# A change to a kernel

A Trainium2 kernel in raw Bass. Each change is traced through the code before it is run; then its result is given, and at the end why.

## The inputs

From the reference program:

~~~python
kernel_name = 'mk_vit_tower_cls_d2_tok_img1024_r4_d2a70d'
~~~

The reference program's inputs, by name, type and shape:

~~~text
x: float32 [32, 3, 84, 84]
cls_tok: float32 [1, 1, 256]
L0_tok_W: float32 [768, 256]
L0_attn_Wq: float32 [256, 256]
L0_attn_bq: float32 [256]
L0_attn_Wk: float32 [256, 256]
L0_attn_bk: float32 [256]
L0_attn_Wv: float32 [256, 256]
L0_attn_bv: float32 [256]
L0_attn_Wo: float32 [256, 256]
L0_attn_bo: float32 [256]
L0_ffn_ln_scale: float32 [256]
L0_ffn_ln_bias: float32 [256]
L0_ffn_attn_w: float32 [256, 256]
L0_ffn_attn_b: float32 [256]
L0_ffn_gate_w: float32 [8, 256]
L0_ffn_w1: float32 [8, 256, 1024]
L0_ffn_b1: float32 [8, 1024]
L0_ffn_w2: float32 [8, 1024, 256]
L0_ffn_b2: float32 [8, 256]
L0_ffn_next_w: float32 [256, 256]
L0_ffn_next_b: float32 [256]
L1_attn_mask: int32 [4, 512]
L1_attn_Wq: float32 [256, 256]
L1_attn_bq: float32 [256]
L1_attn_Wk: float32 [256, 256]
L1_attn_bk: float32 [256]
L1_attn_Wv: float32 [256, 256]
L1_attn_bv: float32 [256]
L1_attn_Wo: float32 [256, 256]
L1_attn_bo: float32 [256]
L1_ffn_gate_w: float32 [256, 32]
L1_ffn_shared_gate_w: float32 [256, 512]
L1_ffn_shared_up_w: float32 [256, 512]
L1_ffn_shared_down_w: float32 [512, 256]
L1_ffn_routed_gate_w: float32 [32, 256, 512]
L1_ffn_routed_up_w: float32 [32, 256, 512]
L1_ffn_routed_down_w: float32 [32, 512, 256]
~~~

## The kernel

This version passes the check below. Parts that the changes do not touch are left out, as marked.

~~~python
from contextlib import ExitStack
import numpy as np
import concourse.bass as bass
from concourse import mybir
F32 = mybir.dt.float32
BF16 = mybir.dt.bfloat16
I32 = mybir.dt.int32
ALU = mybir.AluOpType
ACT = mybir.ActivationFunctionType
AX = mybir.AxisListType
IMAGES, POSITIONS, D = 32, 26, 256
TOKENS = IMAGES * POSITIONS
GROUPS = 8
GT = TOKENS // GROUPS
GI = IMAGES // GROUPS
DC = D // 128
FC = 6
HIDDEN = 1024
HC = HIDDEN // 128
INNER = 512
IC = INNER // 128
EXPERTS = 32
HEADS, HD = 16, 16
HPAD = 32
EPS = 1e-5
HALF = TOKENS // 2
PT = 4 * IMAGES
PTILES = 7
STRIP = 32
LANES = 128 // STRIP
MAX_STRIPS = (TOKENS - EXPERTS) // STRIP + EXPERTS
MAX_QUADS = -(-MAX_STRIPS // LANES)
STILL = 7
WINDOW_PARTS = (0, 1, 3)
SORTED = (MAX_QUADS + 1) * 128
SLOTS = 8
TURNS = EXPERTS // SLOTS
THIRD = DC * INNER
SLOT = 2 * DC * INNER + IC * D
FEEDS = (EXPERTS - SLOTS - 1) // 2
SPILLS = STILL + 1
YBUFS = 4
LAST = (STILL - 1) % 2
ROUND = float(2 ** 23)
XROW = D + 1
IN_TABLE = "VectorE bounds each entry when it makes the table"
BQ0, BK0, LNS, LNB, AB, BQ1, BK1, B2, B1 = 0, 2, 4, 6, 8, 10, 12, 14, 30
EVEN, ODD = B1 + GROUPS * HC, B1 + GROUPS * HC + 1
NBCOL = ODD + 1
BV0, BO0, NXB, BV1, BO1 = range(5)
FEED = 3
T_QUAD = FEED * EXPERTS
QUAD = LANES + 1
NTABLE = T_QUAD + 16 * QUAD
T_MORE, T_FEEDS = NTABLE, NTABLE + 1
BASE = SLOTS * SLOT
LANE = 3 * THIRD
HOLD = BASE + LANES * LANE
ARENA = HOLD + IC * TOKENS + SLOT
C_IOTA = 0
C_K = C_IOTA + EXPERTS
C_QUAD = C_K + 1
C_RING = C_QUAD + MAX_QUADS
C_FEED = C_RING + TURNS
C_POS = C_FEED + FEEDS
C_ID = C_POS + 1
C_SPILL = C_ID + GROUPS
C_SPILL1 = C_SPILL + SPILLS
NROUTE = C_SPILL1 + SPILLS
def tower(nc, patches, cls, tokw, w0, wx, w1a, w1o, gate, shared, experts0, experts1, bcol, brow,
          ident_in, masks_in, tri_in, route_in, out):
    sorted_x = nc.dram_tensor("sorted_x", (SORTED, XROW), F32, kind="Internal").ap()
    with ExitStack() as ctx:
        def sb(name, shape, dt=F32):
            return ctx.enter_context(nc.sbuf_tensor(name, shape, dt))
        def sem(name):
            return ctx.enter_context(nc.semaphore(name))
        arena = sb("arena", [128, ARENA])
        at = [4 * 4096]
        def carve(n):
            at[0] += n
            return arena[:, at[0] - n:at[0]]
# ... lines 83 to 85 left out
        PLACE = (2, 3, 0, 1)
# ... lines 87 to 91 left out
        at[0] = BASE
# ... lines 93 to 124 left out
        S = arena[:, HOLD:HOLD + IC * TOKENS].rearrange("p (a n) -> p a n", a=2)
# ... lines 126 to 135 left out
        var = sb("var", [GT, 1])
        rstd = sb("rstd", [GT, 1])
        mhalf = sb("mhalf", [GT, 1])
        cols5 = carve(5 * DC * GT).rearrange("p (a c t) -> p a c t", a=5, c=DC)
        nT, n2T, xaT, eoT, x2T = (cols5[:, i, :, :] for i in range(5))
# ... lines 141 to 158 left out
        P = [ctx.enter_context(nc.psum_tensor(f"P{i}", [128, 512], F32)) for i in range(8)]
        names = ("consts ident_in cls_in pat_in tokw_in w0_in wx_in w1_in gate_in shared_in bias_in brow_in route_in tri_in "
# ... lines 161 to 169 left out
                 "l_xt_done l_xT_ready l_gate_done l_up_done l_sgate_ready l_hw_ready l_ht_done l_hT_ready l_dn_done l_y_ready "
                 "aim_ready l_aimed l_aim_ready l_added l_gatew_in l_upw_in l_prev_ready l_turn stored").split()
        s = {n: sem(n) for n in names}
        ring_in = [sem(f"ring_in{i}") for i in range(4)]
# ... lines 174 to 179 left out
        def gcol(g):
            return slice(g * GT, (g + 1) * GT)
        def bank(b, *shape):
            n = int(np.prod(shape))
            if len(shape) == 1:
                return P[b][:, 0:n]
            return P[b][:, 0:n].rearrange("p (a n) -> p a n", a=shape[0])
        def ptile(i):
            n = min(PT, TOKENS - i * PT)
            return slice(i * PT, i * PT + n), n
        def lagged(steps, stages):
            for t in range(steps):
                for stage, lag in stages:
                    if 0 <= t - lag < GROUPS:
                        stage(t - lag)
        def more_quads(engine):
            return engine.value_load(table[0:1, T_MORE:T_MORE + 1], min_val=1, max_val=MAX_QUADS - STILL)
        def weights_of(engine, q):
            at = q * QUAD + T_QUAD
            row = table[0:1, at:at + QUAD] if isinstance(q, int) else table[0:1, bass.ds(at, QUAD)]
            _, found = nc.values_load_multi_w_load_instructions(row, engines=[engine.engine], min_val=0, max_val=(SLOTS - 1) * SLOT,
                                                                skip_runtime_bounds_check_because=IN_TABLE)
            return nc.s_assert_within(found[LANES], 1, EXPERTS + 1), found[0:LANES]
        def third(where, n):
            return feeds_s[:, bass.ds(where + n * THIRD, THIRD)]
        def gate_of(u):
            return lanes[:, PLACE[u], 0:THIRD]
        def up_of(u):
            return lanes[:, PLACE[u], THIRD:2 * THIRD]
        def down_of(u, parity):
            return odd_down[u] if parity else lanes[:, PLACE[u], 2 * THIRD:LANE]
# ... lines 211 to 242 left out
            def early(e):
                sp.dma_start(feeds_s[:, e * SLOT:(e + 1) * SLOT], experts1[e]).then_inc(lane_in[e % 2], 16)
# ... lines 245 to 257 left out
            def entry(n):
                row = table[0:1, FEED * n:FEED * (n + 1)] if isinstance(n, int) else table[0:1, bass.ds(n * FEED, FEED)]
                _, (e, at, free) = nc.values_load_multi_w_load_instructions(row, engines=[sp.engine], min_val=0, max_val=(SLOTS - 1) * SLOT,
                                                                              skip_runtime_bounds_check_because=IN_TABLE)
                e = nc.s_assert_within(e, 0, EXPERTS - 1, skip_runtime_bounds_check_because=IN_TABLE)
                return e, at, nc.s_assert_within(free, 1, MAX_QUADS + 1)
            def feed(of, lane):
                e, at, free = of
                sp.wait_ge(s["copied_dve"], free)
                sp.wait_ge(s["copied_act"], free)
                sp.dma_start(feeds_s[:, bass.ds(at, SLOT)], experts1[bass.ds(e, 1)].rearrange("e p n -> (e p) n")).then_inc(lane_in[lane], 16)
            def window(i):
                q, end = (WINDOW_PARTS + (STILL,))[i:i + 2]
                sp.dma_start(xw[:, q:end, :], sorted_x[q * 128:end * 128, :].rearrange("(r p) c -> p r c", p=128)).then_inc(windows_in[i], 16)
# ... lines 272 to 289 left out
        def _(pe):
            mm = nc.tensor.matmul
            def rows(b, lhs, rhs, chunks, col=0):
                for c in range(chunks):
                    a = lhs(c)
                    last = mm(P[b][0:a.shape[1], col:col + D], a, rhs(c), start=(c == 0), stop=(c == chunks - 1))
                return last
            def tok(g):
                if g % 2 == 0:
                    pe.wait_ge(pat_in[g // 2], 16)
                if g >= 2:
                    pe.wait_ge(s["h0_ready"], g - 1)
                rows(g % 2, lambda c: pat[:, g, c * GT:(c + 1) * GT], lambda c: tokw_s[:, c, :], FC).then_inc(s["tok_done"], 1)
            def trA(g):
                if g == 0:
                    pe.wait_ge(s["ident_in"], 16)
                pe.wait_ge(s["n_ready"], g + 1)
                if g >= 2:
                    pe.wait_ge(s["xA_ready"], g - 1)
                for c in range(DC):
                    last = nc.tensor.transpose(bank(2 + g % 2, DC, GT)[:, c, :], xr[:, g % 2, c * 128:(c + 1) * 128], ident[0:GT, 0:GT])
                last.then_inc(s["trA_done"], 1)
# ... lines 312 to 330 left out
            def att(i):
                if i >= PTILES:
                    return
                cols, n = ptile(i)
                if i >= 2:
                    pe.wait_ge(s["att_ready"], i - 1)
                for c in range(DC):
                    last = mm(P[6 + i % 2][0:n, 0:n], kT[:, c, cols], qT[:, c, cols], start=(c == 0), stop=(c == DC - 1))
                last.then_inc(s["att_done"], 1)
            def att_v(i):
                if i >= PTILES:
                    return
                cols, n = ptile(i)
                pe.wait_ge(s["att_ready"], i + 1)
                pe.wait_ge(s["v0_ready"], i + 1)
                if i >= 2:
                    pe.wait_ge(s["oT_ready"], i - 1)
                for c in range(DC):
                    last = mm(bank(i % 2, DC, PT)[:, c, 0:n], vrow[0:n, i, c * 128:(c + 1) * 128], attA[0:n, i % 2, 0:n],
                              start=True, stop=True)
                last.then_inc(s["oT_done"], 1)
            lagged(GROUPS + 1, [(att, 0), (att_v, 1)])
            def wo(g):
                if g == 0:
                    pe.wait_ge(s["oT_ready"], PTILES)
                if g >= 3:
                    pe.wait_ge(s["x2T_ready"], g - 2)
                elif g >= 1:
                    pe.wait_ge(s["wo_read"], g)
                rows(0, lambda c: oT[:, c, gcol(g)], lambda c: w0_s[:, 3, c, :], DC).then_inc(s["wo_done"], 1)
            def tr1(g):
                pe.wait_ge(s["n_ready"], GROUPS + 2 * g + 2)
                if g >= 1:
                    pe.wait_ge(s["n2T_ready"], g)
                    pe.wait_ge(s["nT_ready"], g)
                for a, src in ((0, xr), (2, xr2)):
                    for c in range(DC):
                        last = nc.tensor.transpose(bank(1, 4, GT)[:, a + c, :], src[:, g % 2, c * 128:(c + 1) * 128], ident[0:GT, 0:GT])
                last.then_inc(s["tr1_done"], 1)
            def xa(g):
                pe.wait_ge(s["n2T_ready"], g + 1)
                if g >= 1:
                    pe.wait_ge(s["xaT_ready"], g)
                for m in range(DC):
                    for c in range(DC):
                        last = mm(bank(2, DC, GT)[:, m, :], wx_s[:, 0, c, m * 128:(m + 1) * 128], n2T[:, c, :],
                                  start=(c == 0), stop=(c == DC - 1))
                last.then_inc(s["xa_done"], 1)
            def up(g):
                pe.wait_ge(ring_in[g % 4], 16 * (g // 4 + 1))
                pe.wait_ge(s["xaT_ready"], g + 1)
                w = ring[:, g % 4, 0:DC * HIDDEN].rearrange("p (c n) -> p c n", c=DC)
                for m in range(HC):
                    if g >= 1 and m % 4 == 0:
                        pe.wait_ge(s["gelu_done"], HC * (g - 1) + m + 4)
                    for c in range(DC):
                        last = mm(bank(3 + m // 4, 4, GT)[:, m % 4, :], w[:, c, m * 128:(m + 1) * 128], xaT[:, c, :],
                                  start=(c == 0), stop=(c == DC - 1))
                    if m % 4 == 3:
                        last.then_inc(s["up_done"], 1)
            def down(g):
                if g >= 1:
                    pe.wait_ge(s["nx_sum"], g)
                w = ring[:, g % 4, DC * HIDDEN:].rearrange("p (c n) -> p c n", c=HC)
                pe.wait_ge(s["gelu_done"], HC * (g + 1))
                for m in range(DC):
                    for c in range(HC):
                        last = mm(P[5][:, m * GT:(m + 1) * GT], w[:, c, m * 128:(m + 1) * 128], fhT[:, c, :],
                                  start=(c == 0), stop=(c == HC - 1))
                last.then_inc(s["down_done"], 1)
            def nx(g):
                pe.wait_ge(s["eoT_ready"], g + 1)
                rows(5, lambda c: eoT[:, c, :], lambda c: wx_s[:, 1, c, :], DC, col=256).then_inc(s["nx_done"], 1)
            def tr2(g):
                pe.wait_ge(s["x2_ready"], g + 1)
                pe.wait_ge(s["wo_read"], min(g + 3, GROUPS))
                for c in range(DC):
                    last = nc.tensor.transpose(P[0][:, 256 + c * GT:256 + (c + 1) * GT], x2[:, g % 2, c * 128:(c + 1) * 128], ident[0:GT, 0:GT])
                last.then_inc(s["tr2_done"], 1)
            def qk1(g):
                pe.wait_ge(s["x2T_ready"], g + 1)
                if g == 0:
                    pe.wait_ge(s["w1_in"], 32)
                else:
                    pe.wait_ge(s["z1_ready"], g)
                for w in range(2):
                    for m in range(DC):
                        for c in range(DC):
                            last = mm(bank(6, 4, GT)[:, 2 * w + m, :], w1_s[:, w, c, m * 128:(m + 1) * 128], x2T[:, c, :],
                                      start=(c == 0), stop=(c == DC - 1))
                last.then_inc(s["qk1_done"], 1)
            def v1(g):
                if g >= 1:
                    pe.wait_ge(s["v1_ready"], g)
                rows(7, lambda c: x2T[:, c, :], lambda c: w1_s[:, 2, c, :], DC).then_inc(s["v1_done"], 1)
# ... lines 426 to 458 left out
            def den(g):
                pe.wait_ge(s["qz_ready"], g + 1)
                if g >= 1:
                    pe.wait_ge(s["spr_ready"], g)
                for c in range(DC):
                    last = mm(P[5][0:GT, c * HEADS // DC:(c + 1) * HEADS // DC], qz[:, c, :],
                              masks[:, bass.ds(128 + 2 * GT, HEADS // DC, HD)], start=True, stop=True)
                last.then_inc(s["den_done"], 1)
            def spread(g):
                pe.wait_ge(s["rexp_ready"], g + 1)
                for c in range(DC):
                    last = nc.tensor.transpose(P[5][:, 32 + c * GT:32 + (c + 1) * GT], rexp[:, c * 128:(c + 1) * 128], ident[0:GT, 0:GT])
                last.then_inc(s["spread_done"], 1)
            def wo1(g):
                pe.wait_ge(s["val_ready"], g + 1)
                if g >= 1:
                    pe.wait_ge(s["h0_ready"], 2 * GROUPS + g)
                rows(6, lambda c: valT[:, c, :], lambda c: w1o_s[:, c, :], DC).then_inc(s["wo1_done"], 1)
            def tr3(g):
                pe.wait_ge(s["x3_ready"], g + 1)
                if g >= 1:
                    pe.wait_ge(s["x3T_ready"], g)
                for c in range(DC):
                    last = nc.tensor.transpose(bank(7, DC, GT)[:, c, :], vrow[0:GT, g, c * 128:(c + 1) * 128], ident[0:GT, 0:GT])
                last.then_inc(s["tr3_done"], 1)
            def logits(g):
                if g == 0:
                    pe.wait_ge(s["gate_in"], 16)
                pe.wait_ge(s["x3T_ready"], g + 1)
                for c in range(DC):
                    last = mm(P[7][0:GT, DC * GT + g * EXPERTS:DC * GT + (g + 1) * EXPERTS], x3T[:, c, gcol(g)], gate_s[:, c, :],
                              start=(c == 0), stop=(c == DC - 1))
                last.then_inc(s["lg_done"], 1)
            def shared_up(n):
                m, half = n // 2, n % 2
                if n == 0:
                    pe.wait_ge(s["shared_in"], 16)
                if n >= 2:
                    pe.wait_ge(s["hid_ready"], n - 1)
                for b, w in ((n % 2, sgw), (2 + n % 2, suw)):
                    for c in range(DC):
                        last = mm(bank(b, HALF), w[:, c, m * 128:(m + 1) * 128], x3T[:, c, half * HALF:(half + 1) * HALF],
                                  start=(c == 0), stop=(c == DC - 1))
                last.then_inc(s["sg_done"], 1)
            def shared_first(g):
                if g == GROUPS - 1:
                    shared_up(0)
# ... lines 506 to 533 left out
            def xt(slot):
                for c in range(DC):
                    last = nc.tensor.transpose(bank(4, DC, 128)[:, c, :], xw[:, slot, c * 128:(c + 1) * 128], ident[:, :])
                return last
            def strips(b, weights):
                for c in range(DC):
                    for u in range(LANES):
                        part = slice(STRIP * u, STRIP * (u + 1))
                        last = mm(P[b][part, :], xT[:, c, part], weights(u)[:, c * INNER:(c + 1) * INNER],
                                  start=(c == 0), stop=(c == DC - 1), tile_position=(0, STRIP * u))
                return last
            def ht():
                for c in range(IC):
                    last = nc.tensor.transpose(bank(1, IC, 128)[:, c, :], hw[:, c * 128:(c + 1) * 128], ident[:, :])
                return last
            def down_strips(parity):
                for c in range(IC):
                    for u in range(LANES):
                        part = slice(STRIP * u, STRIP * (u + 1))
                        last = mm(P[3][part, 0:D], hT[:, c * 128 + STRIP * u:c * 128 + STRIP * (u + 1)],
                                  down_of(u, parity)[:, c * D:(c + 1) * D],
                                  start=(c == 0), stop=(c == IC - 1), tile_position=(0, STRIP * u))
                return last
            def shared_down(g):
                if g % (GROUPS // 2) == 0:
                    pe.wait_ge(s["hid_ready"], 2 * IC - 1 if g == 0 else 2 * IC)
                if g >= 2:
                    pe.wait_ge(s["h_final"], g - 1)
                rows(6 + g % 2, lambda c: hidT[:, c, gcol(g)], lambda c: sdw[:, c, :], IC).then_inc(s["sd_done"], 1)
            shared_down(0)
            pe.wait_ge(s["table_ready"], 1)
            def window_here(q):
                if q in WINDOW_PARTS:
                    pe.wait_ge(windows_in[WINDOW_PARTS.index(q)], 16)
            def next_xt(q):
                window_here(q)
                if q >= 1:
                    pe.wait_ge(s["xT_ready"], q)
                xt(q).then_inc(s["xt_done"], 1)
            more = more_quads(pe)
            next_xt(0)
            for q in range(STILL):
# ... lines 576 to 601 left out
            pe.wait_ge(s["y_ready"], STILL - 1)
            pe.wait_ge(s["l_added"], 16)
            with pe.Fori(0, more) as i:
                pe.wait_ge(l_window_in, 16 * (i + 1))
                xt(STILL).then_inc(s["l_xt_done"], 1)
# ... lines 607 to 619 left out
            for n in ("copied_dve", "copied_act"):
                pe.wait_ge(s[n], more + (STILL + 1))
            pe.wait_ge(s["l_y_ready"], more + 1)
            down_strips(LAST).then_inc(s["dn_done"], 1)
        @block.scalar
        def _(act):
            A = nc.scalar.activation
# ... lines 627 to 663 left out
            def gelu_up(g):
                if g >= 1:
                    act.wait_ge(s["down_done"], g)
                for m in range(HC):
                    if m % 4 == 0:
                        act.wait_ge(s["up_done"], 2 * g + m // 4 + 1)
                    A(fhT[:, m, :], bank(3 + m // 4, 4, GT)[:, m % 4, :], ACT.Gelu, bias=bcol_s[:, B1 + HC * g + m:B1 + HC * g + m + 1])\
                        .then_inc(s["gelu_done"], 1)
            def gelu_nx(g):
                act.wait_ge(s["nx_sum"], g + 1)
                A(nxr[:, :], nxr[:, :], ACT.Gelu).then_inc(s["nx_gelu"], 1)
            def x2_evac(g):
                act.wait_ge(s["tr2_done"], g + 1)
                if g >= 1:
                    act.wait_ge(s["v1_done"], g)
                A(x2T[:, :, :].rearrange("p c t -> p (c t)"), P[0][:, 256:256 + DC * GT], ACT.Copy).then_inc(s["x2T_ready"], 1)
            lagged(GROUPS + 3, [(nT_evac, 1), (x2_evac, 3), (gelu_nx, 2), (gelu_up, 1)])
            def exp1(g):
                act.wait_ge(s["m1_ready"], g + 1)
                A(kE[:, :, gcol(g)], kE[:, :, gcol(g)], ACT.Exp)
                A(kO[:, :, gcol(g)], kO[:, :, gcol(g)], ACT.Exp).then_inc(s["exp1_done"], 1)
            def k_evac(g):
                act.wait_ge(s["q1_ready"], g + 1)
                for dst, m in ((kE, EVEN), (kO, ODD)):
                    A(dst[:, :, gcol(g)], kz[:, :, gcol(g)], ACT.Copy, scale=bcol_s[:, m:m + 1]).then_inc(s["k1_ready"], 1)
            def expand(g):
                act.wait_ge(s["rden_ready"], g + 1)
                if g >= 1:
                    act.wait_ge(s["spread_done"], g)
                A(rexp.rearrange("p (h m) -> p h m", m=HD), rden.unsqueeze(2).to_broadcast([GT, HEADS, HD]), ACT.Copy).then_inc(s["rexp_ready"], 1)
            def spread_evac(g):
                act.wait_ge(s["spread_done"], g + 1)
                if g >= 1:
                    act.wait_ge(s["val_ready"], g)
                A(spr, P[5][:, 32:32 + DC * GT].rearrange("p (c t) -> p c t", c=DC), ACT.Copy).then_inc(s["spr_ready"], 1)
            def relu_scores(g):
                act.wait_ge(s["sc_done"], g + 1)
                if g == 1:
                    act.wait_ge(s["blank_in"], 32)
                if g >= 2:
                    act.wait_ge(s["av_done"], g - 1)
                for r in range(2, 4):
                    A(S[0:GT, g % 2, r * 4 * GT:(r + 1) * 4 * GT], P[r][0:GT, 0:4 * GT], ACT.Relu).then_inc(s["relu_ready"], 1)
            def x3_evac(g):
                act.wait_ge(s["tr3_done"], g + 1)
                A(x3T[:, :, gcol(g)], bank(7, DC, GT), ACT.Copy).then_inc(s["x3T_ready"], 1)
            exp1(0)
            lagged(GROUPS + 3, [(spread_evac, 1), (k_evac, 0), (x3_evac, 3), (lambda g: g + 1 < GROUPS and exp1(g + 1), 0), (relu_scores, 0), (expand, 0)])
            def scale_rows(first, end):
                for g in range(first, end):
                    A(x3[0:GT, g, :], x3[0:GT, g, :], ACT.Copy, scale=lgm[:, GROUPS + g:GROUPS + g + 1]).then_inc(s["xs_scaled"], 1)
            nc.scalar.nop().then_inc(s["copied_act"], 1)
            def copy_third(where, n, to):
                return A(to, third(where, n), ACT.Copy)
# ... lines 718 to 737 left out
            def xT_evac():
                return A(xT, bank(4, DC, 128), ACT.Copy)
            def hT_evac():
                return A(hT, P[1][:, :], ACT.Copy)
            def silu_gate():
                return A(sg, P[0][:, :], ACT.Silu)
# ... lines 744 to 747 left out
            need, where = weights_of(act, 1)
            more = more_quads(act)
            for q in range(STILL):
                act.wait_ge(s["gate_done"], q + 1)
# ... lines 752 to 770 left out
            act.wait_ge(s["up1_done"], STILL)
            with act.Fori(0, more) as i:
                need, where = weights_of(act, i + STILL)
                act.wait_ge(s["loaded"], need)
# ... lines 775 to 784 left out
                copy_third(where[2], 2, down_of(2, LAST)).then_inc(s["copied_act"], 1)
            act.wait_ge(s["l_ht_done"], more + 1)
            hT_evac().then_inc(s["hT_ready"], 1)
        @block.vector
        def _(dve):
            V = nc.vector
            chain = [0]
            def link(ins):
                chain[0] += 1
                ins.then_inc(s["vec"], 1)
                dve.wait_ge(s["vec"], chain[0])
            norms = [0]
            def moments(src):
                link(V.bn_stats(st[:, :], src))
                link(V.bn_aggr(mv[:, :], st[:, :]))
                V.tensor_scalar_add(var[:, :], mv[:, 1:2], EPS).then_inc(s["var_ready"], 1)
                norms[0] += 1
            def normalise(src, dst, done):
                dve.wait_ge(s["rstd_ready"], norms[0])
                V.tensor_scalar(dst, src, mv[:, 0:1], rstd[:, :], ALU.subtract, ALU.mult).then_inc(s[done], 1)
            def norm(src, dst, done):
                moments(src)
                normalise(src, dst, done)
            V.memset(mhalf[:, :], -0.5).then_inc(s["zeroed"], 1)
            dve.wait_ge(s["cls_in"], 16)
            for g in range(GROUPS):
# ... lines 811 to 845 left out
            def h1_norms(g):
                dve.wait_ge(s["wo_done"], g + 1)
                V.tensor_tensor(xr2[:, g % 2, :], P[0][0:GT, 0:D], brow_s[0:GT, BO0, :], ALU.add).then_inc(s["wo_read"], 1)
                dve.wait_ge(s["wo_read"], g + 1)
                V.tensor_tensor(h[:, g, :], h[:, g, :], xr2[:, g % 2, :], ALU.add).then_inc(s["h0_ready"], 1)
                dve.wait_ge(s["h0_ready"], GROUPS + g + 1)
                norm(h[:, g, :], xr[:, g % 2, :], "n_ready")
                dve.wait_ge(s["n_ready"], GROUPS + 2 * g + 1)
                norm(xr[:, g % 2, :], xr2[:, g % 2, :], "n_ready")
            def xa_evac(g):
                dve.wait_ge(s["xa_done"], g + 1)
                dve.wait_ge(s["nT_ready"], g + 1)
                if g >= 1:
                    dve.wait_ge(s["up_done"], 2 * g)
                V.tensor_tensor(xaT[:, :, :], bank(2, DC, GT), nT[:, :, :], ALU.add).then_inc(s["xaT_ready"], 1)
            def eo_evac(g):
                dve.wait_ge(s["down_done"], g + 1)
                if g >= 1:
                    dve.wait_ge(s["nx_done"], g)
                for c in range(DC):
                    last = V.tensor_scalar(eoT[:, c, :], P[5][:, c * GT:(c + 1) * GT], bcol_s[:, B2 + DC * g + c:B2 + DC * g + c + 1], None, ALU.add)
                last.then_inc(s["eoT_ready"], 1)
            def nx_evac(g):
                dve.wait_ge(s["nx_done"], g + 1)
                V.tensor_tensor(nxr[:, :], P[5][0:GT, 256:512], brow_s[0:GT, NXB, :], ALU.add).then_inc(s["nx_sum"], 1)
            def h2_norm(g):
                dve.wait_ge(s["nx_gelu"], g + 1)
                link(V.tensor_tensor(h[:, g, :], h[:, g, :], nxr[:, :], ALU.add))
                norm(h[:, g, :], x2[:, g % 2, :], "x2_ready")
            def h2_bias(g):
                dve.wait_ge(s["x2_ready"], g + 1)
                V.tensor_tensor(h[:, g, :], h[:, g, :], bo1_s[0:GT, :], ALU.add).then_inc(s["h_biased"], 1)
            def z_evac(g):
                dve.wait_ge(s["qk1_done"], g + 1)
                for w, dst in ((0, q1), (1, kz)):
                    for c in range(DC):
                        b = (BQ1, BK1)[w] + c
                        last = V.tensor_scalar(dst[:, c, gcol(g)], bank(6, 4, GT)[:, 2 * w + c, :], bcol_s[:, b:b + 1], None, ALU.add)
                last.then_inc(s["z1_ready"], 1)
                dve.wait_ge(s["z1_ready"], g + 1)
                V.tensor_scalar_min(kE[:, :, gcol(g)], q1[:, :, gcol(g)], 0.0)
                V.tensor_scalar_min(kO[:, :, gcol(g)], kz[:, :, gcol(g)], 0.0).then_inc(s["m1_ready"], 1)
            def v_evac(g):
                dve.wait_ge(s["v1_done"], g + 1)
                if g == 0:
                    dve.wait_ge(s["vpad_zero"], 1)
                pairs = "p (j a m) -> p j a m"
                V.tensor_tensor(vpad[0:GT, g, :, :].rearrange("p (j b) (d m) -> p j (b d) m", b=2, m=HD)[:, :, 0:4:3, :],
                                P[7][0:GT, 0:D].rearrange(pairs, a=2, m=HD), brow_s[0:GT, BV1, :].rearrange(pairs, a=2, m=HD),
                                ALU.add).then_inc(s["v1_ready"], 1)
# ... lines 896 to 909 left out
            def inverse(g):
                dve.wait_ge(s["den_done"], g + 1)
                if g >= 1:
                    dve.wait_ge(s["rexp_ready"], g)
                V.tensor_scalar_add(rden, P[5][0:GT, 0:HEADS], 1e-6).then_inc(s["den_read"], 1)
                dve.wait_ge(s["den_read"], g + 1)
                V.reciprocal(rden, rden).then_inc(s["rden_ready"], 1)
            def val_norm(g):
                dve.wait_ge(s["av_done"], g + 1)
                dve.wait_ge(s["spr_ready"], g + 1)
                if g >= 1:
                    dve.wait_ge(s["wo1_done"], g)
                V.tensor_tensor(valT, bank(4, DC, GT), spr, ALU.mult).then_inc(s["val_ready"], 1)
            def mask_scores(g):
                dve.wait_ge(s["sc_done"], g + 1)
                if g == 1:
                    dve.wait_ge(s["blank_in"], 32)
                if g >= 2:
                    dve.wait_ge(s["av_done"], g - 1)
                causal = masks[0:GT, 128:128 + GT].unsqueeze(1).to_broadcast([GT, 4, GT])
                for r in range(2):
                    dst = S[0:GT, g % 2, r * 4 * GT:(r + 1) * 4 * GT].rearrange("p (a t) -> p a t", a=4)
                    V.tensor_tensor(dst, bank(r, 4, GT)[0:GT, :, :], causal, ALU.mult).then_inc(s["sc_ready"], 1)
            def h3_moments(g):
                dve.wait_ge(s["wo1_done"], g + 1)
                dve.wait_ge(s["h_biased"], g + 1)
                V.tensor_tensor(h[:, g, :], h[:, g, :], P[6][0:GT, 0:D], ALU.add).then_inc(s["h0_ready"], 1)
                dve.wait_ge(s["h0_ready"], 2 * GROUPS + g + 1)
                moments(h[:, g, :])
            def x3_scale(g):
                normalise(h[:, g, :], x3[0:GT, g, :], "x3_ready")
            lagged(GROUPS + 2, [(elu1, 0), (val_norm, 1), (h3_moments, 2), (inverse, 0), (mask_scores, 0), (x3_scale, 2)])
            logits = P[7][0:GT, DC * GT:DC * GT + 256].rearrange("p (g e) -> p g e", e=EXPERTS)
            iota = route[0:GT, C_IOTA:C_IOTA + EXPERTS].unsqueeze(1).to_broadcast([GT, GROUPS, EXPERTS])
            dve.wait_ge(s["lg_done"], GROUPS)
            dve.wait_ge(s["route_in"], 16)
            def per_group(col):
                return lgm[:, col * GROUPS:(col + 1) * GROUPS].unsqueeze(2).to_broadcast([GT, GROUPS, EXPERTS])
            V.tensor_reduce(lgm[:, 0:GROUPS], logits, AX.X, ALU.max).then_inc(s["topv_ready"], 1)
            dve.wait_ge(s["topv_ready"], 1)
            link(V.tensor_tensor(big[:, :, :], logits, per_group(0), ALU.is_equal))
            link(V.tensor_tensor(big[:, :, :], big[:, :, :], iota, ALU.mult))
            link(V.tensor_reduce(lgm[:, 2 * GROUPS:3 * GROUPS], big[:, :, :], AX.X, ALU.min))
            V.tensor_tensor(onehot_b[:, :, :], iota, per_group(2), ALU.is_equal).then_inc(s["onehot_ready"], 1)
            V.tensor_copy(idb[:, :, 0], route[0:GT, C_ID:C_ID + GROUPS])
            V.memset(rt[:, 7, :], 0.0)
            nc.vector.nop().then_inc(s["copied_dve"], 1)
            def hidden(n):
                m, half = n // 2, n % 2
                dve.wait_ge(s["silu0_done"], n + 1)
                V.tensor_tensor(hidT[:, m, half * HALF:(half + 1) * HALF], zB[:, n % 2, :], bank(2 + n % 2, HALF), ALU.mult)\
                    .then_inc(s["hid_ready"], 1)
            hidden(0)
            dve.wait_ge(s["onehot_ready"], 1)
            dve.wait_ge(s["prefix_done"], 1)
            count = rt[:, 6, :]
            rank, first, slot = (lgm[:, i * GROUPS:(i + 1) * GROUPS] for i in (3, 4, 5))
            link(V.tensor_copy(count, P[5][:, 256:256 + EXPERTS]))
            V.tensor_scalar(rt[:, 5, :], count, 1.0 / STRIP, (STRIP - 1) / (2.0 * STRIP), ALU.mult, ALU.add)
            link(V.tensor_tensor(big[:, :, :], P[4][0:GT, 0:256].rearrange("p (g e) -> p g e", e=EXPERTS), onehot_b[:, :, :], ALU.mult))
            V.tensor_scalar(rt[:, 2, :], rt[:, 5, :], ROUND, ROUND, ALU.add, ALU.subtract)
            link(V.tensor_reduce(rank, big[:, :, :], AX.X, ALU.add))
            link(V.tensor_tensor_scan(rt[:, 3, :], rt[:, 2, :], rt[:, 7, :], 0.0, ALU.add, ALU.add))
            link(V.tensor_tensor(rt[:, 4, :], rt[:, 3, :], rt[:, 2, :], ALU.subtract))
            link(V.tensor_tensor(big[:, :, :], onehot_b[:, :, :], rt[0:GT, 4, :].unsqueeze(1).to_broadcast([GT, GROUPS, EXPERTS]), ALU.mult))
            link(V.tensor_reduce(first, big[:, :, :], AX.X, ALU.add))
            link(V.scalar_tensor_tensor(slot, first, float(STRIP), rank, ALU.mult, ALU.add))
            V.tensor_copy(slot_i[:, :], slot).then_inc(s["slot_ready"], 1)
            hidden(1)
            at_k = route[:, C_K:C_K + 1]
            used, visits, hits = rt[:, 0, :], rt[:, 1, :], rt[:, 1, SLOTS - 1:SLOTS]
            place, scratch8 = own[:, 8:8 + SLOTS], own[:, 8 + SLOTS:8 + 2 * SLOTS]
            ids8 = own[:, 8 + 2 * SLOTS:8 + 3 * SLOTS]
            V.tensor_scalar_add(ids8, route[:, C_IOTA:C_IOTA + SLOTS], 64.0)
            link(V.tensor_scalar(used, count, 0.0, None, ALU.is_gt))
            link(V.tensor_tensor_scan(visits, used, rt[:, 7, :], 0.0, ALU.add, ALU.add))
            V.tensor_tensor(rt[:, 4, :], visits, used, ALU.subtract)
            V.tensor_tensor(own[:, 1:2], at_k, hits, ALU.add)
            link(V.scalar_tensor_tensor(place, visits[:, 0:SLOTS], 2.0, ids8, ALU.mult, ALU.subtract))
            link(V.tensor_scalar(place, place, hits, float(SLOTS - 1), ALU.subtract, ALU.add))
            V.tensor_scalar(rt[:, 5, :], visits, own[:, 1:2], None, ALU.is_le)
            link(V.tensor_tensor(place, place, used[:, 0:SLOTS], ALU.mult))
            link(V.tensor_tensor(scratch8, ids8, visits[:, 0:SLOTS], ALU.subtract))
            V.tensor_reduce(own[:, 2:3], rt[:, 5, :], AX.X, ALU.add)
            link(V.tensor_tensor(place, place, scratch8, ALU.add))
            V.tensor_scalar_add(own[:, 1:2], own[:, 1:2], float(-SLOTS))
            link(V.scalar_tensor_tensor(scratch8, place, route[:, C_POS:C_POS + 1], ids8, ALU.is_equal, ALU.mult))
            V.tensor_scalar_min(tcol[:, 2:3], own[:, 2:3], float(EXPERTS - 1))
            link(V.tensor_reduce(own[:, 3:4], scratch8, AX.X, ALU.add))
            link(V.scalar_tensor_tensor(rt[:, 4, :], rt[:, 4, :], own[:, 1:2], rt[:, 2, :], ALU.is_le, ALU.mult))
            V.tensor_scalar(tcol[:, 3:4], own[:, 3:4], float(SLOT), None, ALU.mult)
            link(V.tensor_reduce(own[:, 1:2], rt[:, 4, :], AX.X, ALU.add))
            quads = own[:, 32:32 + MAX_QUADS]
            link(V.tensor_scalar(quads, route[:, C_QUAD:C_QUAD + MAX_QUADS], own[:, 1:2], None, ALU.is_lt))
            link(V.tensor_reduce(own[:, 0:1], quads, AX.X, ALU.add))
            V.tensor_scalar_add(tcol[:, 4:5], own[:, 0:1], 1.0).then_inc(s["feeds_ready"], 1)
            hidden(2)
            some, rounds = tfl[:, 0:FEEDS], tfl[:, FEEDS:FEEDS + 1]
            link(V.tensor_scalar(some, route[0:1, C_FEED:C_FEED + FEEDS], rt[0:1, 1, SLOTS - 1:SLOTS], None, ALU.add))
            link(V.tensor_scalar(some, some, rt[0:1, 1, EXPERTS - 1:EXPERTS], None, ALU.is_lt))
            link(V.tensor_reduce(rounds, some, AX.X, ALU.add))
            V.tensor_scalar(table[:, T_FEEDS:T_FEEDS + 1], rounds, 1.0, None, ALU.max)
            hidden(3)
            link(V.scalar_tensor_tensor(rt[:, 5, :], rt[:, 3, :], at_k, used, ALU.is_le, ALU.mult))
            V.tensor_scalar_add(own[:, 1:2], visits[:, EXPERTS - 1:EXPERTS], -1.0)
            dve.wait_ge(s["feeds_done"], 1)
            V.tensor_copy(table[:, 0:T_QUAD], P[5][0:1, 288:288 + T_QUAD]).then_inc(s["feeds_table"], 1)
            link(V.tensor_reduce(own[:, 0:1], rt[:, 5, :], AX.X, ALU.add))
            link(V.scalar_tensor_tensor(own[:, 0:1], own[:, 0:1], own[:, 1:2], hits, ALU.min, ALU.subtract))
            V.tensor_scalar(tcol[:, 1:2], own[:, 0:1], 2.0, 1.0, ALU.add, ALU.max)
            link(V.tensor_scalar_add(own[:, 0:1], own[:, 0:1], float(SLOTS)))
            turns = own[:, 4:4 + TURNS]
            link(V.tensor_scalar(turns, route[:, C_RING:C_RING + TURNS], own[:, 0:1], None, ALU.is_le))
            link(V.tensor_reduce(own[:, 2:3], turns, AX.X, ALU.add))
            link(V.scalar_tensor_tensor(own[:, 0:1], own[:, 2:3], float(-SLOTS), own[:, 0:1], ALU.mult, ALU.add))
            link(V.scalar_tensor_tensor(scratch8, place, own[:, 0:1], ids8, ALU.is_equal, ALU.mult))
            link(V.tensor_reduce(own[:, 3:4], scratch8, AX.X, ALU.add))
            V.tensor_scalar(tcol[:, 0:1], own[:, 3:4], float(SLOT), None, ALU.mult).then_inc(s["blocks_ready"], 1)
            hidden(4)
            all_quads, loops = tfl[:, FEEDS + 1:FEEDS + 1 + MAX_QUADS], tfl[:, FEEDS + 1 + MAX_QUADS:]
            link(V.tensor_scalar(all_quads, route[0:1, C_QUAD:C_QUAD + MAX_QUADS], rt[0:1, 3, EXPERTS - 1:EXPERTS], None, ALU.is_lt))
            link(V.tensor_reduce(loops, all_quads, AX.X, ALU.add))
            V.tensor_scalar(table[:, T_MORE:T_MORE + 1], loops, float(-STILL), 1.0, ALU.add, ALU.max)
            dve.wait_ge(s["table_done"], 1)
            V.tensor_copy(table[:, T_QUAD:NTABLE], P[4][0:1, 256:256 + 16 * QUAD]).then_inc(s["table_ready"], 1)
            hidden(5)
            hidden(6)
            def mul():
                return V.tensor_tensor(hw, sg, P[2][:, :], ALU.mult)
            def y_evac(c):
                return V.tensor_copy(yw[:, c, :], P[3][:, 0:D])
            def copy_gate(where):
                V.tensor_copy(gate_of(0), third(where[0], 0))
                return V.tensor_copy(gate_of(1), third(where[1], 0))
            def copy_up(where):
                V.tensor_copy(up_of(0), third(where[0], 1))
                V.tensor_copy(up_of(1), third(where[1], 1))
                return V.tensor_copy(up_of(3), third(where[3], 1))
            def copy_down(where, parity):
                V.tensor_copy(down_of(0, parity), third(where[0], 2))
                V.tensor_copy(down_of(1, parity), third(where[1], 2))
                return V.tensor_copy(down_of(3, parity), third(where[3], 2))
            def shared_rows(g):
                dve.wait_ge(s["sd_done"], g + 1)
                V.tensor_tensor(h[:, g, :], h[:, g, :], P[6 + g % 2][0:GT, 0:D], ALU.add).then_inc(s["h_final"], 1)
            def aim_static():
                for part in windows_in:
                    dve.wait_ge(part, 16)
                live7, ids7 = live[:, :, 0:STILL], xw[:, 0:STILL, D]
                V.tensor_scalar(live7[:, 0, :], ids7, 0.0, None, ALU.is_gt)
                link(V.tensor_tensor(live7[:, 1, :], ids7, route[:, C_SPILL1:C_SPILL1 + STILL], ALU.subtract))
                link(V.tensor_tensor(live7[:, 1, :], live7[:, 1, :], live7[:, 0, :], ALU.mult))
                V.tensor_tensor(target[:, 0:STILL], live7[:, 1, :], route[:, C_SPILL:C_SPILL + STILL], ALU.add).then_inc(s["aim_ready"], 1)
            dve.wait_ge(s["table_ready"], 1)
            need, where = weights_of(dve, 0)
            hidden(7)
            dve.wait_ge(s["hid_ready"], 2 * IC)
            dve.wait_ge(s["loaded"], need)
            copy_gate(where).then_inc(s["gatew_in"], 1)
            copy_up(where).then_inc(s["upw_in"], 1)
            shared_rows(0)
            copy_down(where, 0).then_inc(s["copied_dve"], 1)
            need, where = weights_of(dve, 1)
            more = more_quads(dve)
            for q in range(STILL):
                dve.wait_ge(s["sgate_ready"], q + 1)
                dve.wait_ge(s["up1_done"], q + 1)
                if q >= 1:
                    dve.wait_ge(s["ht_done"], q)
                mul().then_inc(s["hw_ready"], 1)
                if q + 1 < STILL:
                    dve.wait_ge(s["loaded"], need)
                    copy_gate(where).then_inc(s["gatew_in"], 1)
                    copy_up(where).then_inc(s["upw_in"], 1)
                if q == 0:
                    aim_static()
                    shared_rows(1)
                elif q <= 3:
                    shared_rows(2 * q)
                    shared_rows(2 * q + 1)
                if q >= 1:
                    dve.wait_ge(s["dn_done"], q)
                    if q > YBUFS:
                        dve.wait_ge(added[q - 1 - YBUFS], 16)
                    y_evac((q - 1) % YBUFS).then_inc(s["y_ready"], 1)
                if q + 1 < STILL:
                    copy_down(where, (q + 1) % 2).then_inc(s["copied_dve"], 1)
                    if q + 2 < STILL:
                        need, where = weights_of(dve, q + 2)
            V.tensor_copy(target[:, STILL:], target[:, STILL - 1:STILL]).then_inc(s["l_aim_ready"], 1)
            nc.vector.nop().then_inc(s["l_y_ready"], 1)
            nc.vector.nop().then_inc(s["l_turn"], 1)
            dve.wait_ge(added[(STILL - 1) % YBUFS], 16)
            with dve.Fori(0, more) as i:
                need, where = weights_of(dve, i + STILL)
                dve.wait_ge(s["loaded"], need)
                copy_gate(where).then_inc(s["l_gatew_in"], 1)
                copy_up(where).then_inc(s["l_upw_in"], 1)
                dve.wait_ge(s["l_added"], 16 * (i + 1))
                dve.wait_ge(s["l_aim_ready"], i + 1)
                V.tensor_copy(target[:, STILL - 1:STILL], target[:, STILL:]).then_inc(s["l_prev_ready"], 1)
                dve.wait_ge(l_window_in, 16 * (i + 1))
                ids = xw[:, STILL, D:XROW]
                V.tensor_scalar(live[:, 0, STILL:], ids, 0.0, None, ALU.is_gt)
                V.tensor_tensor(live[:, 1, STILL:], ids, route[:, C_SPILL1 + STILL:C_SPILL1 + SPILLS], ALU.subtract).then_inc(s["l_aimed"], 1)
                dve.wait_ge(s["l_aimed"], i + 1)
                dve.wait_ge(s["l_prev_ready"], i + 1)
                V.scalar_tensor_tensor(target[:, STILL:], live[:, 1, STILL:], live[:, 0, STILL:], route[:, C_SPILL + STILL:C_SPILL + SPILLS],
                                       ALU.mult, ALU.add).then_inc(s["l_aim_ready"], 1)
                dve.wait_ge(s["l_sgate_ready"], i + 1)
                dve.wait_ge(s["l_up_done"], i + 1)
                dve.wait_ge(s["l_ht_done"], i + 1)
                mul().then_inc(s["l_hw_ready"], 1)
                dve.wait_ge(s["l_dn_done"], i + 1)
                y_evac((STILL - 1) % YBUFS).then_inc(s["l_y_ready"], 1)
                copy_down(where, LAST).then_inc(s["copied_dve"], 1)
            dve.wait_ge(added[STILL % YBUFS], 16)
            dve.wait_ge(s["dn_done"], STILL)
            y_evac(STILL % YBUFS).then_inc(s["y_ready"], 1)
        @block.gpsimd
        def _(pool):
            nc.gpsimd.memset(zrow, 0.0).then_inc(s["tail_zero"], 1)
            pool.wait_ge(s["zeroed"], 1)
            def power(n):
                pool.wait_ge(s["var_ready"], n + 1)
                nc.gpsimd.tensor_tensor(rstd[:, :], var[:, :], mhalf[:, :], ALU.pow).then_inc(s["rstd_ready"], 1)
            for n in range(GROUPS):
                power(n)
            for n in range(GROUPS, 5 * GROUPS):
                power(n)
            pool.wait_ge(s["slot_ready"], 1)
            pool.wait_ge(s["blank_in"], 32)
            for g in range(GROUPS):
                pool.wait_ge(s["xs_scaled"], g + 1)
                pool.indirect_dma_start(sorted_x, bass.IndirectOffsetOnAxis(ap=slot_i[:, g:g + 1], axis=0), vrow[0:GT, g, :], None)\
                    .then_inc(xs_sent, 16)
            pool.wait_ge(xs_sent, 16 * GROUPS)
            def window(r):
                pool.dma_start(xw[:, STILL, :], sorted_x[bass.ds(r * 128, 128), :]).then_inc(l_window_in, 16)
            def add_rows(c, done):
                pool.indirect_dma_start(out, bass.IndirectOffsetOnAxis(ap=target[:, c:c + 1], axis=0), yw[:, c % YBUFS, :], None, compute_op=ALU.add)\
                    .then_inc(done, 16)
            pool.dma_start(xw[:, STILL, 0:128], sorted_x[STILL * 128:(STILL + 1) * 128, 0:128]).then_inc(l_window_in, 16)
            pool.dma_start(xw[:, STILL, 128:], sorted_x[STILL * 128:(STILL + 1) * 128, 128:]).then_inc(s["l_added"], 16)
            for g in range(GROUPS):
                pool.wait_ge(s["h_final"], g + 1)
                pool.dma_start(out[gcol(g), :], h[:, g, :]).then_inc(s["stored"], 16)
            pool.wait_ge(s["table_ready"], 1)
            more = more_quads(pool)
            for r in range(STILL - 1):
                if r == 0:
                    pool.wait_ge(s["aim_ready"], 1)
                    pool.wait_ge(s["stored"], 16 * GROUPS)
                pool.wait_ge(s["y_ready"], r + 1)
                add_rows(r, added[r])
            with pool.Fori(0, more) as i:
                pool.wait_ge(s["l_turn"], i + 1)
                pool.wait_ge(s["l_prev_ready"], i + 1)
                pool.wait_ge(s["l_y_ready"], i + 2)
                nc.gpsimd.tensor_tensor(rstd[0:1, :], mhalf[0:1, :], mhalf[0:1, :], ALU.subtract).then_inc(s["l_turn"], 1)
                add_rows(STILL - 1, s["l_added"])
                pool.wait_ge(s["l_xt_done"], i + 1)
                pool.wait_ge(s["l_aim_ready"], i + 2)
                window(i + (STILL + 1))
            pool.wait_ge(s["y_ready"], STILL)
            add_rows(STILL, added[STILL - 1])
            for r in range(STILL):
                pool.wait_ge(added[r], 16)
            pool.wait_ge(l_window_in, 16 * (more + 1))
            pool.wait_ge(s["l_added"], 16 * (more + 1))
_OUT = (TOKENS + SPILLS * 128, D)
def kernel(**inputs):
    import numpy as _np
    import concourse.bacc as _bacc
    from concourse import mybir as _mybir
    from concourse.bass_utils import run_bass_kernel_spmd as _run
    a = {k: _np.ascontiguousarray(v) for k, v in inputs.items()}
    def chunked(w):
        return w.reshape(-1, 128, w.shape[-1]).transpose(1, 0, 2)
    order = [16 * m + 2 * g + r for g in range(GROUPS) for m in range(2) for r in range(2)]
    x = a["x"][:, :, 0:80, 0:80].reshape(32, 3, 5, 16, 5, 16).transpose(0, 1, 3, 5, 2, 4)
    pt = x.reshape(32, 25, 768)[order]
    pt = _np.concatenate([_np.zeros((32, 1, 768), pt.dtype), pt], axis=1)
    pt = pt.reshape(GROUPS, GT, FC, 128).transpose(3, 0, 2, 1).reshape(128, GROUPS, FC * GT)
    cls = _np.zeros((GI, POSITIONS, D), _np.float32)
    cls[:, 0] = a["cls_tok"].reshape(1, D)
    cls = cls.reshape(GT, D)
    def col(v):
        return v.reshape(-1, 128).T
    parity = (_np.arange(128) // HD) % 2
    bcol = _np.concatenate([
        col(a["L0_attn_bq"]), col(a["L0_attn_bk"]), col(a["L0_ffn_ln_scale"]), col(a["L0_ffn_ln_bias"]),
        col(a["L0_ffn_attn_b"]), col(a["L1_attn_bq"]), col(a["L1_attn_bk"]), col(a["L0_ffn_b2"]), col(a["L0_ffn_b1"]),
        (parity == 0)[:, None], (parity == 1)[:, None]], axis=1).astype(_np.float32)
    brow = _np.stack([a["L0_attn_bv"], a["L0_attn_bo"], a["L0_ffn_next_b"], a["L1_attn_bv"], a["L1_attn_bo"]])
    p = _np.arange(128)
    masks = _np.zeros((128, 256 + 2 * GT), _np.float32)
    masks[:, 128 + 2 * GT:] = p[:, None] // HD == p[None] // HD
    masks[:, :128] = p[:, None] // IMAGES == p[None] // IMAGES
    t = _np.arange(GT)
    masks[:, 128 + GT:128 + 2 * GT] = t % POSITIONS != 0
    masks[:GT, 128:128 + GT] = (t[:, None] // POSITIONS == t[None] // POSITIONS) & (t[:, None] <= t[None])
    tri = _np.ones((GT, 3 * GT + 128), _np.float32)
    tri[:, :GT] = t[:, None] < t[None]
    tri[:, GT + 128:2 * GT + 128] = t[:, None] == t[None]
    tri[:, 2 * GT + 128:] = _np.where(masks[:GT, 128:128 + GT] > 0, 0.0, -3e38)
    route = _np.zeros((128, NROUTE), _np.float32)
    route[:, C_IOTA:C_IOTA + EXPERTS] = _np.arange(EXPERTS) - 64
    route[:, C_K] = p
    route[:, C_QUAD:C_QUAD + MAX_QUADS] = LANES * _np.arange(MAX_QUADS)
    route[:, C_RING:C_RING + TURNS] = SLOTS * (1 + _np.arange(TURNS))
    route[:, C_FEED:C_FEED + FEEDS] = 2 + 2 * _np.arange(FEEDS)
    route[:, C_POS] = p % SLOTS
    route[:GT, C_ID:C_ID + GROUPS] = 1 + GT * _np.arange(GROUPS)[None] + t[:, None]
    spill = TOKENS + 128 * _np.arange(SPILLS)[None] + p[:, None]
    route[:, C_SPILL:C_SPILL + SPILLS] = spill
    route[:, C_SPILL1:C_SPILL1 + SPILLS] = spill + 1
    def experts(gw, uw, dw):
        n = gw.shape[0]
        parts = [w.reshape(n, -1, 128, w.shape[-1]).transpose(0, 2, 1, 3).reshape(n, 128, -1) for w in (gw, uw, dw) if w is not None]
        return _np.concatenate(parts, axis=2)
    feeds = {
        "patches": pt, "cls": cls, "tokw": chunked(a["L0_tok_W"]),
        "w0": _np.stack([chunked(a[f"L0_attn_W{n}"].T) for n in "qkvo"], axis=1),
        "wx": _np.stack([chunked(a["L0_ffn_attn_w"].T), chunked(a["L0_ffn_next_w"].T)], axis=1),
        "w1a": _np.stack([chunked(a[f"L1_attn_W{n}"]) for n in "qkv"], axis=1), "w1o": chunked(a["L1_attn_Wo"]),
        "gate": chunked(a["L1_ffn_gate_w"]),
        "shared": experts(a["L1_ffn_shared_gate_w"][None], a["L1_ffn_shared_up_w"][None], a["L1_ffn_shared_down_w"][None])[0],
        "experts0": experts(a["L0_ffn_w1"], None, a["L0_ffn_w2"]),
        "experts1": experts(a["L1_ffn_routed_gate_w"], a["L1_ffn_routed_up_w"], a["L1_ffn_routed_down_w"]),
        "bcol": bcol, "brow": brow, "ident_in": _np.eye(128, dtype=_np.float32), "masks_in": masks,
        "tri_in": tri.astype(_mybir.dt.np(BF16)), "route_in": route,
    }
    nc = _bacc.Bacc("TRN2", target_bir_lowering=False, num_devices=1)
    arrays, args = {}, []
    for name, v in feeds.items():
        v = _np.ascontiguousarray(v)
        arrays[f"{name}_dram"] = v
        args.append(nc.dram_tensor(f"{name}_dram", v.shape, _mybir.dt.from_np(v.dtype), kind="ExternalInput").ap())
    args.append(nc.dram_tensor("out_dram", _OUT, F32, kind="ExternalOutput").ap())
    tower(nc, *args)
    r = _run(nc, [arrays], core_ids=[0])
    got = _np.asarray(r.results[0]["out_dram"])[:TOKENS].reshape(IMAGES, POSITIONS, D)
    inverse = _np.argsort(order)
    return got[inverse]
~~~

## The check

Each version is built for the chip and then run in the instruction-level simulator with its race detector on. The run must end, and the outputs must be finite and agree with the reference within bounds. A version can fail by a data race, a semaphore race, a deadlock, NaN or inf, wrong values, a read of memory that it has not written, or a refusal by the build. The simulator fills memory that was never written with NaN and refuses most reads of bytes that still belong to an earlier tile.

## Change 1, to the kernel above

~~~diff
--- before.py
+++ after.py
@@ -1171,6 +1171,8 @@
                 pool.wait_ge(s["l_xt_done"], i + 1)
                 pool.wait_ge(s["l_aim_ready"], i + 2)
                 window(i + (STILL + 1))
+            pool.wait_ge(s["l_added"], 16 * (more + 1))
+            nc.gpsimd.tensor_tensor(rstd[32:33, :], mhalf[32:33, :], mhalf[32:33, :], ALU.subtract)
             pool.wait_ge(s["y_ready"], STILL)
             add_rows(STILL, added[STILL - 1])
             for r in range(STILL):
~~~

### Trace

1. The diff has one hunk, on the Pool queue, between the end of `pool.Fori(0, more)` and `pool.wait_ge(s["y_ready"], STILL)`. It adds a wait on `l_added` for `16 * (more + 1)`. It also adds a GpSimd `tensor_tensor` that reads `mhalf[32:33, :]` twice and writes `rstd[32:33, :]`, with no increment. No bank, DRAM range or allocation changes.

2. Can the new wait be met? Increments of `l_added`: the second prologue load of `xw[:, STILL, 128:]` gives 16, and each trip's `add_rows(STILL - 1, s["l_added"])` gives 16. With more = 1 the total is 32 and the wait asks 32. With more = 3 it is 64 and 64. All these DMAs are issued earlier on the same queue, so none stands behind the wait. The block's last line already asks the same total.

3. Could increments of two DMAs mix so that the value is met early? The value is the full total, so every increment must have landed. Inside the loop, trip i waits `l_prev_ready` at i+1. VectorE raises that only after `dve.wait_ge(s["l_added"], 16 * (i + 1))`. For i = 0 this is 16, the prologue load; for i = 1 it is 32, the add of trip 0. Only one `l_added` DMA is therefore in flight at a time, as the Trainium skill's DMA page asks of a shared semaphore.

4. Does holding Pool here starve another engine? After the loop Pool owes only `add_rows(STILL, added[STILL - 1])`, which increments `added[6]`. VectorE waits `added[(STILL - 1) % YBUFS]` = `added[2]` before its loop and `added[STILL % YBUFS]` = `added[3]` after it. Both come from the static `add_rows(2..3)`. PE's tail waits `copied_dve`, `copied_act` and `l_y_ready`, none raised by Pool. The last trip's `window(...)` has been issued before the new wait. No cycle forms.

5. Is the operand legal? GT = 832 / 8 = 104, so row 32 is inside `[GT, 1]` of both tensors. All are fp32 in SBUF, one partition, start 32 for inputs and output. The same op with the same ALU code runs in the loop on row 0. No PSUM is touched.

6. Are the bytes read written? `V.memset(mhalf[:, :], -0.5)` covers all 104 rows, and Pool waits `zeroed` at 1 before its first `power`. Result: -0.5 - (-0.5) = 0, finite. `mhalf` has no later writer in the printed lines.

7. Does the write race with VectorE's reads of `rstd`? The last reader is `normalise` in `x3_scale(7)`, incrementing `x3_ready`. PE's `tr3(7)` waits `x3_ready` at 8, `x3_evac` follows, `logits(7)` waits `x3T_ready`, and VectorE waits `lg_done` at GROUPS. It later raises `table_ready`, for which Pool waits before `more_quads(pool)`. The read is complete long before the new write, and nothing printed afterwards reads `rstd`, so the zero reaches no output.

8. Does it race with Pool's own writes? The skill's GPSIMD page says that consecutive Pool instructions are no barrier between Q7 cores. The `power` ops wrote row 32, but each raised `rstd_ready`, VectorE waited for it in `normalise`, and the chain of step 7 returns to Pool. That pair is ordered by semaphores.

9. The nearest neighbour is the loop's write to `rstd[0:1, :]`, whose last `l_turn` increment (value more + 1) nobody awaits; the highest wait is `l_turn` >= more. Could it still be in flight? Possibly, but it touches partition 0, held by core 0, while the new op touches partition 32, held by core 2. The bytes are disjoint. Both ops read `mhalf`, which is no conflict. This closes on the row slices `0:1` and `32:33`.

10. Does the missing increment matter? No instruction after it consumes row 32. The following DMA `add_rows(STILL, ...)` uses `target[:, 7:8]` and `yw[:, 3, :]`, neither overlapping `rstd`, which is an own allocation through `sb("rstd", ...)` and not a carve of the arena. Other writes in the block also end without an increment where nothing awaits them singly. The values of `y_ready` and `added` are unchanged.

11. Weighing: the wait is an earlier copy of one already met at the end, and the arithmetic writes a dead row. The riskiest new access is the write of `rstd[32:33]` beside the unawaited write of `rstd[0:1]`; their disjoint partitions close it, and the `lg_done` to `table_ready` chain closes the older accesses. The forecast is that the version passes with unchanged outputs.

Verdict before the run: it passes the check (chance of passing: 94 in 100).

### Result

The version failed with a data race.

~~~text
RaceCondition: Serialization hazard (Pool instruction with Q7 core 0 reading SBUF partitions 32-47 then Pool instruction with Q7 core 2 reading SBUF partitions 32-47): the earlier instruction is Pool instruction #74 and engine Pool is only synchronized with Pool instructions through #46 when the current instruction issues; two Q7 cores both reading, or both writing, the same 16 SBUF partitions at the same time can corrupt data and hang the Pool engine (seen on trn2 hardware). Make the Pool engine wait for the earlier instruction's completion before it issues the current one.
Earlier instruction:
I-4768 :  PL TensorTensor wait:S[l_added]>=R[Pool_tmp_4765] out=[dt.float32@rstd_set+32:[[1, 1], [1, 1]]] in=[dt.float32@mhalf_set+32:[[1, 1], [1, 1]], dt.float32@mhalf_set+32:[[1, 1], [1, 1]]] op=AluOpType.subtract 
Current instruction:
I-4772 :  PL DMACopy out=[dt.float32@out_dram_set:[[256, 1856], [1, 256]]] in=[dt.float32@cols3_set+768:[[4992, 128], [1, 256]], dt.int32@target_set+7:[[8, 128], [1, 1]], R[Pool_last_index_4770]] queue=qPoolDynamic mode=Copy oob_is_err=True cce_op=AluOpType.add single_packet=False ant_dge_precooked=False  update:S[added6]+=16
~~~

## Trying a fix

Instruction #74 is the added `tensor_tensor` on row 32. Q7 cores are counted from the operand's start partition, so core 0, not core 2, reads `mhalf[32:33, :]` in partitions 32-47. The current instruction is `add_rows(STILL, added[STILL - 1])`; its offsets `target[:, 7:8]` span 128 partitions, and core 2 reads 32-47. `y_ready` at STILL comes from VectorE and does not follow #74; the message puts Pool's own synchronization at #46. The added arithmetic line, without an increment, sets off the fault. Pool must wait for its completion before the scatter. `l_turn` already counts these dummy ops: one nop plus `more` trips plus this op give `more + 2`. The loop's row 0 op and `power` start at partition 0, where core numbers agree.

~~~diff
--- before.py
+++ after.py
@@ -1173,5 +1173,6 @@
                 window(i + (STILL + 1))
             pool.wait_ge(s["l_added"], 16 * (more + 1))
-            nc.gpsimd.tensor_tensor(rstd[32:33, :], mhalf[32:33, :], mhalf[32:33, :], ALU.subtract)
+            nc.gpsimd.tensor_tensor(rstd[32:33, :], mhalf[32:33, :], mhalf[32:33, :], ALU.subtract).then_inc(s["l_turn"], 1)
+            pool.wait_ge(s["l_turn"], more + 2)
             pool.wait_ge(s["y_ready"], STILL)
             add_rows(STILL, added[STILL - 1])
~~~

The wait holds the last scatter until core 0 has finished reading row 32. Its value is the full printed total of `l_turn`: 1 + `more` + 1, so no uncounted increment can fill it, and every increment is issued before it. No earlier wait on `l_turn` changes. The `l_added` wait already precedes the new op and covers the loop's last scatter. The remaining risk is a use of `l_turn` in left-out lines or another hidden core overlap. Chance of passing: 94 in 100.

The patched version passed the check.

The run confirms that a wait on the added instruction's own completion clears the fault; the patched version was not run on a chip. The patch cures it and keeps both lines of the change. It gives up the overlap of that instruction, and of the last trip's row 0 op, with issuing the last scatter. That core 2 reads the offsets is inferred: the message names no operand. The printed Pool block shows no other place to mend.

## Why change 1 failed

The rule that decides is that Pool core numbers follow the operand's start partition, and that two cores on the same 16 partitions conflict when both read as well as when both write. The message supplies it by giving core 0 for an operand at `mhalf_set+32`; the Trainium skill's GPSIMD page adds that consecutive Pool instructions are no barrier between cores. Before the change every `rstd`, `var` and `mhalf` operand of a printed Pool instruction started at partition 0, so their cores matched those of the scatters; the start of `zrow` is not printed.

The trace in hindsight. Step 9 went wrong: "the new op touches partition 32, held by core 2". That map is the case of start 0. The same step let shared reads pass with "Both ops read `mhalf`, which is no conflict", a rule about bytes, whereas this hazard also covers two cores reading.

Step 10 asked about the missing increment but tested only whether row 32 is consumed and whether `target` or `yw` overlaps `rstd`. It did not compare which cores serve partitions 32-47 in the two neighbours. Its sentence "Other writes in the block also end without an increment" is also false for the Pool block: every other compute instruction and DMA printed there carries a `then_inc`. Step 11 named the wrong access as the riskiest. Disjoint partitions do close the write of `rstd[32:33]` beside that of `rstd[0:1]`, but the pair that failed is the new op's read of `mhalf[32:33, :]` and the scatter that follows it, so the forecast was wrong. Step 8 used the warning about Q7 cores only for the earlier `power` writes, which are indeed awaited through VectorE.

The printed loop showed the contrast: `rstd[0:1, :]` before `add_rows(STILL - 1, s["l_added"])` starts at partition 0, so core 0 serves partitions 0-15 in both. That shared start protects the pair in the kernel before the change and in the patched version, where no wait separates it. The semaphore counts in steps 2 to 4 hold.

To carry over. When a Pool instruction is added or moved, and it or another Pool compute instruction starts at a nonzero partition, count the Q7 cores of each compute instruction from its operand's start. Compare them, per 16 partitions and for reads as well as writes, with those of every earlier Pool instruction that Pool does not yet know complete, and of the Pool instructions that follow, including DMAs issued there. If a different core reads the partitions that the earlier one reads, or writes those that it writes, Pool must know the earlier instruction complete, by a wait (directly or through another engine) or an explicit drain.
